# A change to a kernel

A Trainium2 kernel in Tile for eight cores. Each change is traced through the code before it is run; then its result is given, and at the end why.

## The inputs

From the reference program:

~~~python
kernel_name = 'mk_seq_postln_d1_jaxref_r4_91b065'
~~~

The reference program's inputs, by name, type and shape, before any split over the cores:

~~~text
L0_attn_hidden_states: bfloat16 [8, 1024, 256]
L0_attn_Wq: bfloat16 [256, 256]
L0_attn_bq: bfloat16 [256]
L0_attn_Wk: bfloat16 [256, 256]
L0_attn_bk: bfloat16 [256]
L0_attn_Wv: bfloat16 [256, 256]
L0_attn_bv: bfloat16 [256]
L0_attn_Wo: bfloat16 [256, 256]
L0_attn_bo: bfloat16 [256]
L0_ffn_ln1_g: bfloat16 [256]
L0_ffn_ln1_b: bfloat16 [256]
L0_ffn_w1: bfloat16 [1024, 256]
L0_ffn_b1: bfloat16 [1024]
L0_ffn_ln2_g: bfloat16 [1024]
L0_ffn_ln2_b: bfloat16 [1024]
L0_ffn_w2: bfloat16 [256, 1024]
L0_ffn_b2: bfloat16 [256]
~~~

## The kernel

This version passes the check below.

~~~python
from contextlib import ExitStack
import concourse.bass as bass
from concourse import mybir
from concourse.libnrt import (
    PhysicalAddress,
    get_dma_mask_from_physical,
    logical_to_physical_core_id,
)
ACT = mybir.ActivationFunctionType
ALU = mybir.AluOpType
AX = mybir.AxisListType
ENG = mybir.EngineType
BF16 = mybir.dt.bfloat16
F32 = mybir.dt.float32
EPS = 1e-5
CORES = ("core_a", "core_b", "hbm")
def input_shard_spec():
    return {
        "L0_attn_hidden_states": (CORES, None, None),
        "L0_ffn_w1": (CORES, None),
        "L0_ffn_w2": (None, CORES),
        "L0_ffn_ln2_g": (CORES,),
        "L0_ffn_ln2_b": (CORES,),
    }
def kernel(tc, ins, outs):
    nc = tc.nc
    out = outs[0]
    x = ins["L0_attn_hidden_states"]
    PE, DVE, SC, GP = nc.tensor, nc.vector, nc.scalar, nc.gpsimd
    with ExitStack() as ctx:
        cst = ctx.enter_context(tc.tile_pool(name="cst", bufs=1))
        wrk = ctx.enter_context(tc.tile_pool(name="wrk", bufs=3))
        ps_mm = ctx.enter_context(tc.tile_pool(name="psmm", bufs=8, space=bass.MemoryType.PSUM))
        def T(shape, dt, name):
            return cst.tile(shape, dt, name=name)
        def mm():
            return ps_mm.tile([128, 512], F32, name="mmps", tag="mm")
        def tpt():
            return ps_mm.tile([128, 2, 512], BF16, name="tpps", tag="mm")
        po_t = mm
        CHUNKS = [(0, 1), (1, 1), (2, 1), (3, 1), (4, 1), (5, 1), (6, 1), (7, 1)]
        NCH = len(CHUNKS)
        recv = [T([128, 8, n * 256], BF16, "recv%d" % k) for k, (_, n) in enumerate(CHUNKS)]
        sc_all = T([128, 8, 2], F32, "sc_all")
        t1_all = T([128, 8, 2, 128], BF16, "t1_all")
        t2c = T([128, 8, 258], BF16, "t2c")
        DVE.memset(t2c[:, :, 256:257], 1.0 / 1024.0)
        DVE.memset(t2c[:, :, 257:258], -1.0 / 1024.0)
        p4_all = T([128, 8, 4], F32, "p4_all")
        shared = [sc_all[:], t1_all[:], t2c[:], p4_all[:]] + [r[:] for r in recv]
        ctx.enter_context(tc.manual_schedule())
        cc = ctx.enter_context(
            tc.collective(replica_groups=[list(range(8))], shared_outs=shared, sems=4 + NCH))
        sem_sc, sem_t1, sem_t2, sem_p4 = cc.sems[0:4]
        sem_o = cc.sems[4:]
        def peer(arm, r):
            base = arm.logical - arm.logical % 8
            phys = logical_to_physical_core_id(base + r, arm.node_id_4)
            return PhysicalAddress.from_phys(phys, node_id=arm.node_id_4), phys
        def push(arm, dst, src, sem, r):
            pa, phys = peer(arm, r)
            mask = get_dma_mask_from_physical(arm.pa.phys, phys)
            cc.remote_dma(dst, src, remote_sem=sem, pid=pa.pnc, routing_id=pa.rid, dma_engine_mask=mask)
            return bin(mask).count("1")
        def push_all(arm, dst, src, sem):
            near, far = [], []
            cross = 0
            for d in range(8):
                pa, phys = peer(arm, d)
                mask = get_dma_mask_from_physical(arm.pa.phys, phys)
                one = bass.Dst(dst, rid=pa.rid, pnc=pa.pnc, write_sem=sem.sem)
                if mask == 0xFFFF:
                    near.append(one)
                else:
                    far.append(one)
                    cross |= mask
            assert len(near) == 4 and len(far) == 4 and bin(cross).count("1") == 8
            cc.remote_dma_fused([
                bass.RemoteDMATransfer(dma_engine_mask=0xFFFF & ~cross, src=bass.Src(src), dsts=near),
                bass.RemoteDMATransfer(dma_engine_mask=cross, src=bass.Src(src), dsts=far),
            ])
        x_sb = T([128, 8, 256], BF16, "x_sb")
        xv = x[0, :, :].rearrange("(p t) d -> p t d", t=8)
        wn = {nm: T([128, 2, 256], BF16, nm + "_n") for nm in ("Wk", "Wv", "Wq", "Wo")}
        wsh = T([128, 512], BF16, "wsh")
        def wload(eng, nm):
            eng.dma_start(wn[nm][:], ins["L0_attn_" + nm][:, :].rearrange("(c p) d -> p c d", p=128))
        warm = T([128, 128], BF16, "warm")
        DVE.memset(warm[:], 0.0)
        bpad = T([128, 256], BF16, "bpad")
        DVE.memset(bpad[:], 0.0)
        off = {}
        vrowa = T([128, 128], BF16, "vrowa")
        DVE.memset(vrowa[:], 0.0)
        vrowb = T([128, 128], BF16, "vrowb")
        DVE.memset(vrowb[:], 0.0)
        bvrow = T([128, 256], BF16, "bvrow")
        DVE.memset(bvrow[:], 0.0)
        def rows(dst, eng, lst):
            r0 = 0
            for nm, n in lst:
                eng.dma_start(dst[r0:r0 + n, :], ins[nm][:].rearrange("(c p) -> c p", p=128))
                off[nm] = r0
                r0 += n
        wload(nc.scalar, "Wk")
        nc.sync.dma_start(x_sb[:, 0:2, :], xv[:, 0:2, :])
        nc.scalar.dma_start(wsh[:, 256:512].rearrange("p (c h) -> p c h", c=2),
                            ins["L0_ffn_w2"][:, :].rearrange("(c p) h -> p c h", p=128))
        nc.sync.dma_start(wsh[:, 0:256], ins["L0_ffn_w1"][:, :])
        nc.sync.dma_start(x_sb[:, 2:4, :], xv[:, 2:4, :])
        nc.scalar.dma_start(bpad[0:1, :], ins["L0_attn_bk"][:].unsqueeze(0))
        nc.sync.dma_start(x_sb[:, 4:6, :], xv[:, 4:6, :])
        nc.sync.dma_start(x_sb[:, 6:8, :], xv[:, 6:8, :])
        rows(vrowa, nc.sync, [("L0_attn_bq", 2)])
        bo_b = T([128, 256], BF16, "bo_b")
        nc.sync.dma_start(bo_b[:], ins["L0_attn_bo"][:].partition_broadcast(128))
        wload(nc.sync, "Wq")
        nc.sync.dma_start(bvrow[0:1, :], ins["L0_attn_bv"][:].unsqueeze(0))
        wload(nc.sync, "Wv")
        wload(nc.sync, "Wo")
        rows(vrowb, nc.sync, [("L0_ffn_ln2_g", 1), ("L0_ffn_ln2_b", 1), ("L0_ffn_b2", 2), ("L0_ffn_ln1_g", 2),
                              ("L0_ffn_ln1_b", 2), ("L0_ffn_b1", 8)])
        SC.preload_act_table_set("natural_log_exp_and_others")
        ones = T([128, 128], BF16, "ones")
        DVE.memset(ones[:], 1.0)
        ones_f = T([128, 128], F32, "ones_f")
        DVE.memset(ones_f[:], 1.0)
        eps6 = T([128, 1], F32, "eps6")
        DVE.memset(eps6[:], 1e-6)
        inv1024 = T([128, 1], BF16, "inv1024")
        DVE.memset(inv1024[:], 1.0 / 1024.0)
        ident = T([128, 128], BF16, "ident")
        GP.memset(ident[:], 0.0)
        GP.affine_select(out=ident[:], in_=ident[:], compare_op=ALU.not_equal, fill=1.0, base=0,
                         pattern=[[-1, 128]], channel_multiplier=1)
        hm8 = T([128, 8], BF16, "hm8")
        GP.memset(hm8[:], 1.0)
        GP.affine_select(out=hm8[:], in_=hm8[:], compare_op=ALU.is_ge, fill=0.0, base=0,
                         pattern=[[-16, 8]], channel_multiplier=1)
        GP.affine_select(out=hm8[:], in_=hm8[:], compare_op=ALU.is_ge, fill=0.0, base=15,
                         pattern=[[16, 8]], channel_multiplier=-1)
        dsel = T([128, 1152], BF16, "dsel")
        GP.memset(dsel[:], 0.0)
        wkT = T([128, 2, 256], BF16, "wkT")
        wvT = T([128, 2, 256], BF16, "wvT")
        wqT = T([128, 2, 256], BF16, "wqT")
        woT = T([128, 2, 256], BF16, "woT")
        xT = T([128, 2, 1024], BF16, "xT")
        k_sb = T([128, 8, 256], BF16, "k_sb")
        q_sb = T([128, 2, 1024], BF16, "q_sb")
        def w_transpose(nm, dst, ev):
            tp = tpt()
            for dc in range(2):
                for c in range(2):
                    PE.transpose(tp[:, dc, c * 128:(c + 1) * 128], wn[nm][:, c, dc * 128:(dc + 1) * 128], ident[:])
            if ev is None:
                return tp
            ev(dst[:], tp[:, :, 0:256])
        def x_transpose(pr, ev):
            tp = tpt()
            for tt in range(2):
                for dc in range(2):
                    PE.transpose(tp[:, dc, tt * 128:(tt + 1) * 128],
                                 x_sb[:, pr * 2 + tt, dc * 128:(dc + 1) * 128], ident[:])
            ev(xT[:, :, pr * 256:(pr + 1) * 256], tp[:, :, 0:256])
        kps, fr, fe = {}, {}, {}
        def k_proj(pr):
            pk = mm()
            kps[pr] = pk
            for tt in range(2):
                t = pr * 2 + tt
                sl = slice(t * 128, (t + 1) * 128)
                o = pk[:, tt * 256:(tt + 1) * 256]
                PE.matmul(o, xT[:, 0, sl], wkT[:, 0, :], start=True, stop=False)
                PE.matmul(o, xT[:, 1, sl], wkT[:, 1, :], start=False, stop=False)
                PE.matmul(o, ones[:], bpad[:], start=False, stop=True)
        def f_exp(key):
            fe[key] = wrk.tile([128, 512], BF16, name="fe")
            SC.activation(fe[key][:], fr[key][0][:], ACT.Exp, scale=fr[key][1])
        def k_relu(pr, eng=SC):
            r = wrk.tile([128, 512], F32, name="fr")
            if eng is SC:
                SC.activation(r[:], kps[pr][:], ACT.Relu, scale=-1.0)
            else:
                DVE.tensor_scalar(r[:], kps[pr][:], 0.0, None, ALU.min)
            fr[pr] = (r, -1.0 if eng is SC else 1.0)
        def k_max(pr):
            DVE.scalar_tensor_tensor(out=k_sb[:, pr * 2:pr * 2 + 2, :].rearrange("p t d -> p (t d)"), in0=kps[pr][:],
                                     scalar=1.0, in1=fe[pr][:], op0=ALU.add, op1=ALU.max)
        hps = mm()
        ksps = mm()
        def h_acc(pr):
            for tt in range(2):
                t = pr * 2 + tt
                for g in range(2):
                    PE.matmul(ksps[:, g:g + 1], k_sb[:, t, g * 128:(g + 1) * 128], ones[:, 0:1],
                              start=(t == 0 and g == 0), stop=(t == 7), skip_group_check=True)
                for c in range(2):
                    PE.matmul(hps[:, c * 256:(c + 1) * 256], x_sb[:, t, c * 128:(c + 1) * 128], k_sb[:, t, :],
                              start=(t == 0 and c == 0), stop=(t == 7), skip_group_check=True)
        qps = {}
        def q_proj(n, g):
            pq = mm()
            qps[n, g] = pq
            ns = slice(n * 512, (n + 1) * 512)
            gs = slice(g * 128, (g + 1) * 128)
            for dc in range(2):
                PE.matmul(pq[:], wqT[:, dc, gs], xT[:, dc, ns], start=(dc == 0), stop=(dc == 1))
        def q_relu(n, g, eng=SC):
            r = wrk.tile([128, 512], F32, name="fr")
            p = qps[n, g]
            if eng is SC:
                SC.activation(r[:], p[:], ACT.Relu, scale=-1.0, bias=nbq[:, g:g + 1])
            else:
                DVE.tensor_scalar(r[:], p[:], bq[:, g:g + 1], 0.0, ALU.add, ALU.min)
            fr[n, g] = (r, -1.0 if eng is SC else 1.0)
        def q_max(n, g):
            DVE.scalar_tensor_tensor(out=q_sb[:, g, n * 512:(n + 1) * 512], in0=qps[n, g][:], scalar=bq1[:, g:g + 1],
                                     in1=fe[n, g][:], op0=ALU.add, op1=ALU.max)
        absum = T([128, 2], F32, "absum")
        junk = T([128, 256], BF16, "junk")
        sc_send = T([128, 2], F32, "sc_send")
        cmat = T([128, 2, 256], BF16, "cmat")
        hm = T([128, 8, 16], BF16, "hm")
        hmf = hm[:].rearrange("p a b -> p (a b)")
        emat = T([128, 4, 16, 16], BF16, "emat")
        emv = emat[:].rearrange("p c (g b) i -> p c g (b i)", g=2)
        nhalf = T([128, 8], F32, "nhalf")
        cola = T([128, 4], F32, "cola")
        colb = T([128, 16], F32, "colb")
        nbq = T([128, 2], F32, "nbq")
        bq1 = T([128, 2], F32, "bq1")
        bq = cola[:, 0:2]
        ksb = T([128, 2], BF16, "ksb")
        krow = T([128, 256], BF16, "krow")
        DVE.memset(krow[:], 0.0)
        xb = T([128, 8, 256], BF16, "xb")
        lnb = T([128, 1], BF16, "lnb")
        def col(nm, i=0, n=1):
            return colb[:, off[nm] + i:off[nm] + i + n]
        ksum = T([128, 2], F32, "ksum")
        h_sb = T([128, 2, 256], BF16, "h_sb")
        kvm = T([128, 2, 128], BF16, "kvm")
        m_sb = T([128, 2, 256], BF16, "m_sb")
        qn = T([128, 2, 1024], BF16, "qn")
        s2 = T([128, 2], F32, "s2")
        delta = T([128, 2], F32, "delta")
        thr = T([128, 2], F32, "thr")
        nthr = T([128, 2], F32, "nthr")
        gd = T([128, 1], F32, "gd")
        thi = T([128, 512], BF16, "thi")
        tlo = T([128, 512], BF16, "tlo")
        tq = T([128, 512], BF16, "tq")
        t1s = T([128, 2, 128], BF16, "t1s")
        t2s = T([128, 256], BF16, "t2s")
        t2raw = T([128, 256], BF16, "t2raw")
        p4s = T([128, 4], F32, "p4s")
        hn = T([128, 8, 256], BF16, "hn")
        xc = T([128, 8, 256], F32, "xc")
        hT = T([128, 2, 1024], BF16, "hT")
        st = T([128, 8, 6], F32, "st")
        mv = T([128, 8, 2], F32, "mv")
        rin = T([128, 2, 8], F32, "rin")
        rr = T([128, 2, 8], F32, "rr")
        rho = T([128, 8], F32, "rho")
        s4 = T([128, 4], F32, "s4")
        ccol = T([128, 4], BF16, "ccol")
        crow = T([128, 256], F32, "crow")
        t2f = T([128, 256], BF16, "t2f")
        py = {}
        sc4 = T([128, 4, 2], F32, "sc4")
        sc2 = T([128, 2, 2], F32, "sc2")
        def scales():
            GP.tensor_tensor(out=sc4[:], in0=sc_all[:, 0:4, :], in1=sc_all[:, 4:8, :], op=ALU.add)
            GP.tensor_tensor(out=sc2[:], in0=sc4[:, 0:2, :], in1=sc4[:, 2:4, :], op=ALU.add)
            GP.tensor_tensor(out=s2[:], in0=sc2[:, 0, :], in1=sc2[:, 1, :], op=ALU.add)
            GP.tensor_scalar(thr[:], s2[:], 0.5 / 262144.0, 0.5e-5, ALU.mult, ALU.max)
            GP.tensor_scalar(nthr[:], s2[:], -0.5 / 262144.0, -0.5e-5, ALU.mult, ALU.min)
            GP.tensor_scalar(delta[:], s2[:], 1.0 / 262144.0, 1e-5, ALU.mult, ALU.max)
        def quant(i, step):
            sl = slice(i * 256, (i + 1) * 256)
            w = wsh[:, sl]
            if step == 0:
                GP.tensor_scalar(thi[:, sl], w, thr[:, i:i + 1], None, ALU.is_gt)
            elif step == 1:
                GP.tensor_scalar(tlo[:, sl], w, nthr[:, i:i + 1], None, ALU.is_lt)
            else:
                GP.tensor_tensor(out=tq[:, sl], in0=thi[:, sl], in1=tlo[:, sl], op=ALU.subtract)
        def den(n):
            dn = mm()
            k = 0
            for g in range(2):
                for c in range(4):
                    o = c * 256 + g * 128
                    PE.matmul(dn[:, 0:128], dsel[:, o:o + 128], q_sb[:, g, (n * 4 + c) * 128:(n * 4 + c + 1) * 128],
                              start=(k == 0), stop=(k == 7))
                    k += 1
            return dn
        def den_act(dn):
            ln = wrk.tile([128, 128], F32, name="lnz")
            z = wrk.tile([128, 128], BF16, name="zz")
            SC.activation(ln[:], dn[:, 0:128], ACT.Ln, bias=eps6[:])
            SC.activation(z[:], ln[:], ACT.Exp, scale=-1.0)
            return z
        def normq(n, z, pr):
            zb = mm()
            for g in range(2):
                for cc_ in range(2):
                    o = g * 256 + cc_ * 128
                    PE.matmul(zb[:, o:o + 128], emv[:, pr * 2 + cc_, g, :], z[:], start=True, stop=True)
            ns = slice(n * 512 + pr * 256, n * 512 + (pr + 1) * 256)
            DVE.tensor_tensor(out=qn[:, :, ns], in0=q_sb[:, :, ns], in1=zb[:].rearrange("p (g t) -> p g t", g=2),
                              op=ALU.mult)
        def x_bo(t):
            GP.tensor_tensor(out=xb[:, t, :], in0=x_sb[:, t, :], in1=bo_b[:], op=ALU.add)
        def y_pre(pr):
            py[pr] = mm()
            PE.matmul(py[pr][:], ident[:], xb[:, pr * 2:pr * 2 + 2, :].rearrange("p t d -> p (t d)"),
                      start=True, stop=False, skip_group_check=True)
        def y_mm(pr):
            for tt in range(2):
                sl = slice((pr * 2 + tt) * 128, (pr * 2 + tt + 1) * 128)
                o = py[pr][:, tt * 256:(tt + 1) * 256]
                for g in range(2):
                    PE.matmul(o, qn[:, g, sl], m_sb[:, g, :], start=False, stop=(g == 1), skip_group_check=True)
        def yt(t):
            return py[t // 2][:, (t % 2) * 256:(t % 2) * 256 + 256]
        def y_var(*ts):
            for t in ts:
                DVE.bn_stats(st[:, t, :], yt(t))
            for t in ts:
                DVE.bn_aggr(mv[:, t, :], st[:, t, :])
        def y_norm(t):
            DVE.tensor_scalar(hn[:, t, :], yt(t), mv[:, t, 0:1], rr[:, 1, t:t + 1], ALU.subtract, ALU.mult)
        def h_tr(n, engs, keep=0):
            for dc in range(2):
                tp = tpt()
                for i in range(4):
                    PE.transpose(tp[:, 0, i * 128:(i + 1) * 128], hn[:, n * 4 + i, dc * 128:(dc + 1) * 128], ident[:])
                    for _ in range(keep if dc == 0 and i < 3 else 0):
                        PE.matmul(keep_ps[:, 0:128], warm[:], warm[:], start=True, stop=True)
                o = hT[:, dc, n * 512:(n + 1) * 512]
                if engs[dc] is SC:
                    SC.activation(o, tp[:, 0, :], ACT.Identity,
                                  scale=col("L0_ffn_ln1_g", dc), bias=col("L0_ffn_ln1_b", dc))
                else:
                    DVE.tensor_scalar(o, tp[:, 0, :], col("L0_ffn_ln1_g", dc), col("L0_ffn_ln1_b", dc),
                                      ALU.mult, ALU.add)
        def r_pow(ts):
            n = ts.stop - ts.start
            DVE.tensor_scalar(rin[:, 1, ts], mv[:, ts, 1], 1.0 + EPS, EPS * EPS, ALU.mult, ALU.add)
            GP.tensor_tensor(out=rr[:, 1, ts], in0=rin[:, 1, ts], in1=nhalf[:, 0:n], op=ALU.pow)
            DVE.tensor_scalar(rin[:, 0, ts], mv[:, ts, 1], EPS, None, ALU.add)
        def rho_pow(ts):
            n = ts.stop - ts.start
            GP.tensor_tensor(out=rr[:, 0, ts], in0=rin[:, 0, ts], in1=nhalf[:, 0:n], op=ALU.pow)
            GP.tensor_tensor(out=rho[:, ts], in0=rin[:, 1, ts], in1=rr[:, 1, ts], op=ALU.mult)
            GP.tensor_tensor(out=rho[:, ts], in0=rho[:, ts], in1=rr[:, 0, ts], op=ALU.mult)
        def x1_mul(t):
            GP.tensor_tensor(out=xc[:, t, :], in0=hn[:, t, :], in1=rho[:, t:t + 1].to_broadcast([128, 256]), op=ALU.mult)
        def x1_add(t):
            GP.tensor_tensor(out=xc[:, t, :], in0=xc[:, t, :], in1=crow[:], op=ALU.add)
        def x1_res(t):
            DVE.scalar_tensor_tensor(out=xc[:, t, :], in0=hn[:, t, :], scalar=rho[:, t:t + 1], in1=crow[:],
                                     op0=ALU.mult, op1=ALU.add)
        def warm_up(n):
            wps = mm()
            for _ in range(n):
                PE.matmul(wps[:, 0:128], warm[:], warm[:], start=True, stop=True)
            return wps
        warm_up(22)
        w_transpose("Wk", wkT, DVE.tensor_copy)
        x_transpose(0, DVE.tensor_copy)
        for i in range(2):
            SC.activation(junk[:], wsh[:, i * 256:(i + 1) * 256], ACT.Abs, accum_out=absum[:, i:i + 1])
        x_transpose(1, DVE.tensor_copy)
        k_proj(0)
        pa = mm()
        PE.matmul(pa[:, 0:2], ones_f[:], absum[:], start=True, stop=True)
        DVE.tensor_copy(sc_send[:], pa[:, 0:2])
        GP.memset(cmat[:], -1.0 / 256.0)
        for c in range(2):
            GP.affine_select(out=cmat[:, c, :], in_=cmat[:, c, :], compare_op=ALU.not_equal,
                             fill=1.0 - 1.0 / 256.0, base=c * 128, pattern=[[-1, 256]], channel_multiplier=1)
        GP.tensor_copy(hm[:], hm8[:].unsqueeze(2).to_broadcast([128, 8, 16]))
        GP.memset(nhalf[:], -0.5)
        for arm in tc.SwitchCoreId([ENG.Pool], n=256):
            push_all(arm, sc_all[:, arm.logical % 8, :], sc_send[:], sem_sc)
        GP.tensor_copy(emat[:], ident[:].rearrange("p (c r) -> p c r", r=32)[:, :, 0:16].unsqueeze(3)
                       .to_broadcast([128, 4, 16, 16]))
        cc.wait_inc(sem_sc, 64, acquire=[sc_all[:]])
        x_transpose(2, DVE.tensor_copy)
        k_relu(0)
        k_proj(1)
        f_exp(0)
        k_relu(1)
        x_transpose(3, DVE.tensor_copy)
        k_proj(2)
        f_exp(1)
        k_max(0)
        w_transpose("Wq", wqT, DVE.tensor_copy)
        k_relu(2, DVE)
        k_proj(3)
        k_relu(3)
        f_exp(2)
        f_exp(3)
        for t in range(3):
            x_bo(t)
        tpv = tpt()
        PE.transpose(tpv[:, 0, 0:128], vrowa[:], ident[:])
        DVE.tensor_copy(cola[:], tpv[:, 0, 0:4])
        DVE.tensor_scalar(nbq[:], cola[:, 0:2], -1.0, None, ALU.mult)
        DVE.tensor_scalar(bq1[:], cola[:, 0:2], 1.0, None, ALU.add)
        k_max(1)
        q_proj(0, 0)
        q_relu(0, 0)
        q_proj(0, 1)
        f_exp((0, 0))
        h_acc(0)
        h_acc(1)
        k_max(2)
        k_max(3)
        q_relu(0, 1, DVE)
        f_exp((0, 1))
        scales()
        for k in range(3):
            quant(0, k)
        q_max(0, 0)
        h_acc(2)
        h_acc(3)
        DVE.tensor_copy(ksum[:], ksps[:, 0:2])
        DVE.tensor_copy(ksb[:], ksum[:])
        for g in range(2):
            SC.activation(
                dsel[:].rearrange("p (c r) -> p c r", r=288)[:, :, g * 136:g * 136 + 8],
                hm8[:].unsqueeze(1).to_broadcast([128, 4, 8]), ACT.Copy, scale=ksum[:, g:g + 1])
        SC.copy(h_sb[:].rearrange("p c d -> p (c d)"), hps[:])
        wv_ps = w_transpose("Wv", wvT, None)
        pkr = mm()
        for g in range(2):
            PE.matmul(pkr[0:1, g * 128:(g + 1) * 128], ksb[:, g:g + 1], ident[:], start=True, stop=True)
        wo_ps = w_transpose("Wo", woT, None)
        q_max(0, 1)
        DVE.tensor_copy(wvT[:], wv_ps[:, :, 0:256])
        SC.copy(krow[0:1, :], pkr[0:1, 0:256])
        dn0 = den(0)
        z0 = den_act(dn0)
        SC.copy(woT[:], wo_ps[:, :, 0:256])
        pkv = mm()
        for g in range(2):
            gs = slice(g * 128, (g + 1) * 128)
            for dc in range(2):
                PE.matmul(pkv[:, gs], wvT[:, dc, gs], h_sb[:, dc, gs], start=(dc == 0), stop=False)
            PE.matmul(pkv[:, gs], bvrow[:, gs], krow[:, gs], start=False, stop=True)
        for g in range(2):
            DVE.tensor_tensor(out=kvm[:, g, :], in0=pkv[:, g * 128:(g + 1) * 128], in1=hmf, op=ALU.mult)
        q_proj(1, 0)
        tp = tpt()
        for dc in range(2):
            PE.transpose(tp[:, dc, 0:128], tq[:, dc * 128:(dc + 1) * 128], ident[:])
        PE.transpose(tp[:, 0, 128:256], vrowb[:], ident[:])
        DVE.tensor_copy(t1s[:], tp[:, :, 0:128])
        DVE.tensor_copy(colb[:], tp[:, 0, 128:144])
        normq(0, z0, 0)
        y_pre(0)
        pm = mm()
        for g in range(2):
            PE.matmul(pm[:, g * 256:(g + 1) * 256], kvm[:, g, :], woT[:, g, :], start=True, stop=True)
        SC.copy(m_sb[:].rearrange("p g d -> p (g d)"), pm[:])
        q_relu(1, 0)
        x_bo(3)
        for k in range(3):
            quant(1, k)
        normq(0, z0, 1)
        for arm in tc.SwitchCoreId([ENG.Pool], n=256):
            push_all(arm, t1_all[:, arm.logical % 8, :, :], t1s[:], sem_t1)
        x_bo(4)
        x_bo(5)
        f_exp((1, 0))
        q_proj(1, 1)
        q_relu(1, 1)
        y_pre(1)
        y_mm(0)
        y_mm(1)
        DVE.tensor_tensor(out=gd[:], in0=col("L0_ffn_ln2_g"), in1=delta[:, 1:2], op=ALU.mult)
        DVE.tensor_copy(lnb[:], col("L0_ffn_ln2_b"))
        y_var(0, 1)
        r_pow(slice(0, 2))
        p2 = mm()
        for c in range(2):
            PE.matmul(p2[:, 0:256], tq[:, 256 + c * 128:256 + (c + 1) * 128], cmat[:, c, :], start=(c == 0), stop=(c == 1))
        SC.copy(t2raw[:], p2[:, 0:256])
        SC.activation(t2s[:], p2[:, 0:256], ACT.Identity, scale=gd[:])
        f_exp((1, 1))
        SC.preload_act_table_set("gelu_and_others")
        pp = mm()
        for c in range(2):
            PE.matmul(pp[:, c:c + 1], t2raw[:, c * 128:(c + 1) * 128], lnb[:], start=True, stop=True)
        for c in range(2):
            PE.matmul(pp[:, 2 + c:3 + c], t2s[:, c * 128:(c + 1) * 128], inv1024[:], start=True, stop=True)
        y_var(2, 3)
        r_pow(slice(2, 4))
        DVE.tensor_copy(p4s[:], pp[:, 0:4])
        for arm in tc.SwitchCoreId([ENG.Pool], n=256):
            push_all(arm, p4_all[:, arm.logical % 8, :], p4s[:], sem_p4)
        rho_pow(slice(0, 4))
        x_bo(6)
        x_bo(7)
        warm_up(12)
        y_pre(2)
        keep_ps = warm_up(4)
        for t in range(4):
            y_norm(t)
        h_tr(0, (SC, DVE), 3)
        for t in range(4):
            x1_mul(t)
        cc.wait_inc(sem_t1, 64, acquire=[t1_all[:]])
        cc.wait_inc(sem_p4, 64, acquire=[p4_all[:]])
        gT = T([128, 8, 1024], BF16, "gT")
        g2 = T([128, 8, 1024], BF16, "g2")
        osb = [T([128, n * 256], BF16, "osb%d" % k) for k, (_, n) in enumerate(CHUNKS)]
        nv = T([128, 8], F32, "nv")
        vv = T([128, 8], F32, "vv")
        rs = T([128, 8], F32, "rs")
        sz = T([128, 8], F32, "sz")
        rf = T([128, 8], F32, "rf")
        def ffn1(n, j):
            ns = slice(n * 512, (n + 1) * 512)
            pf = mm()
            for dc in range(2):
                PE.matmul(pf[:], t1_all[:, j, dc, :], hT[:, dc, ns], start=(dc == 0), stop=(dc == 1))
            SC.activation(gT[:, j, ns], pf[:], ACT.Gelu, scale=delta[:, 0:1], bias=col("L0_ffn_b1", j))
        def g_sq(n, j, eng):
            ns = slice(n * 512, (n + 1) * 512)
            if eng is SC:
                SC.activation(g2[:, j, ns], gT[:, j, ns], ACT.Square)
            else:
                eng.tensor_tensor(out=g2[:, j, ns], in0=gT[:, j, ns], in1=gT[:, j, ns], op=ALU.mult)
        po = {}
        def ffn2(t, js):
            if t not in po:
                po[t] = mm()
            p = po[t]
            sl = slice(t * 128, (t + 1) * 128)
            for j in js:
                PE.matmul(p[:, 0:258], gT[:, j, sl], t2c[:, j, 0:258], start=(j == 0), stop=(j == 7), skip_group_check=True)
                PE.matmul(p[:, 258:259], g2[:, j, sl], t2c[:, j, 256:257], start=False, stop=(j == 7), skip_group_check=True)
        zbuf = {}
        zt1 = {}
        for t in range(4, 8):
            zt1[t] = T([128, 257], F32, "zt1_%d" % t)
            DVE.memset(zt1[t][:, 256:257], 16.0 * EPS ** 0.5)
        def tail_nv(t, p):
            c = slice(t, t + 1)
            DVE.tensor_scalar(nv[:, c], p[:, 256:257], p[:, 257:258], p[:, 258:259], ALU.mult, ALU.add)
            DVE.tensor_scalar(vv[:, c], nv[:, c], EPS, EPS, ALU.add, ALU.max)
            GP.tensor_tensor(out=rs[:, c], in0=vv[:, c], in1=nhalf[:, 0:1], op=ALU.pow)
        def tail_z(t, p):
            c = slice(t, t + 1)
            zbuf[t] = wrk.tile([128, 256], F32, name="zt")
            DVE.scalar_tensor_tensor(out=zbuf[t][:], in0=p[:, 0:256], scalar=rs[:, c], in1=xc[:, t, :],
                                     op0=ALU.mult, op1=ALU.add)
        def tail_sq(t):
            c = slice(t, t + 1)
            jk = wrk.tile([128, 256], F32, name="jk2")
            DVE.tensor_tensor_reduce(out=jk[:], in0=zbuf[t][:], in1=zbuf[t][:], scale=1.0 / 256.0, scalar=EPS,
                                     op0=ALU.mult, op1=ALU.add, accum_out=sz[:, c])
            GP.tensor_tensor(out=rf[:, c], in0=sz[:, c], in1=nhalf[:, 0:1], op=ALU.pow)
        def tail_z2(t, p):
            c = slice(t, t + 1)
            DVE.scalar_tensor_tensor(out=zt1[t][:, 0:256], in0=p[:, 0:256], scalar=rs[:, c], in1=xc[:, t, :],
                                     op0=ALU.mult, op1=ALU.add)
            jk = wrk.tile([128, 257], F32, name="jk3")
            SC.activation(jk[:], zt1[t][:], ACT.Square, scale=0.0625, accum_out=sz[:, c])
            GP.tensor_tensor(out=rf[:, c], in0=sz[:, c], in1=nhalf[:, 0:1], op=ALU.pow)
        def tail_c2(t):
            SC.activation(osb[t][:], zt1[t][:, 0:256], ACT.Copy, scale=rf[:, t:t + 1])
            ship(t)
        def tail_c(t):
            c = slice(t, t + 1)
            k = [i for i, (a, n) in enumerate(CHUNKS) if a <= t < a + n][0]
            o = (t - CHUNKS[k][0]) * 256
            DVE.tensor_scalar(osb[k][:, o:o + 256], zbuf[t][:], rf[:, c], None, ALU.mult)
        ov = out[:, :, :].rearrange("r (p t) d -> p r t d", t=8)
        def ship(k):
            t0, n = CHUNKS[k]
            ts = slice(t0, t0 + n)
            for arm in tc.SwitchCoreId([ENG.Pool, ENG.SP], n=256):
                r = arm.logical % 8
                if r:
                    push(arm, recv[k][:, r, :], osb[k][:], sem_o[k], 0)
                else:
                    cc.wait_entry_barrier(synchronizes=[recv[k][:]])
                    nc.sync.dma_start(ov[:, 0, ts, :], osb[k][:].rearrange("p (t d) -> p t d", t=n))
                    total = sum(bin(get_dma_mask_from_physical(peer(arm, s)[1], arm.pa.phys)).count("1")
                                for s in range(1, 8))
                    cc.wait_inc(sem_o[k], total, acquire=[recv[k][:]])
                    nc.sync.dma_start(ov[:, 1:8, ts, :], recv[k][:, 1:8, :].rearrange("p r (t d) -> p r t d", t=n))
        def gather_t2():
            DVE.tensor_reduce(out=s4[:], in_=p4_all[:].rearrange("p r f -> p f r"), op=ALU.add, axis=AX.X)
            DVE.scalar_tensor_tensor(out=ccol[:, 0:2], in0=s4[:, 0:2], scalar=delta[:, 1:2],
                                     in1=col("L0_ffn_b2", 0, 2), op0=ALU.mult, op1=ALU.add)
            DVE.tensor_copy(ccol[:, 2:4], s4[:, 2:4])
            pb = mm()
            for qi in range(2):
                for c in range(2):
                    PE.matmul(pb[:, qi * 256:(qi + 1) * 256],
                              ccol[:, qi * 2 + c:qi * 2 + c + 1].to_broadcast([128, 128]), cmat[:, c, :],
                              start=(c == 0), stop=(c == 1))
            return pb
        def send_t2(pb):
            DVE.tensor_tensor(out=t2f[:], in0=t2s[:], in1=pb[:, 256:512], op=ALU.subtract)
            SC.copy(crow[:], pb[:, 0:256])
            for arm in tc.SwitchCoreId([ENG.Pool], n=256):
                push_all(arm, t2c[:, arm.logical % 8, 0:256], t2f[:], sem_t2)
            cc.wait_inc(sem_t2, 64, acquire=[t2c[:]])
        ffn1(0, 0)
        pb = gather_t2()
        q_max(1, 0)
        ffn1(0, 1)
        send_t2(pb)
        q_max(1, 1)
        ffn1(0, 2)
        ffn1(0, 3)
        g_sq(0, 0, SC)
        dn1 = den(1)
        zr = T([128, 128], F32, "zr")
        z1 = T([128, 128], BF16, "z1")
        DVE.tensor_scalar(zr[:], dn1[:, 0:128], 1e-6, None, ALU.add)
        DVE.reciprocal(out=zr[:], in_=zr[:])
        DVE.tensor_copy(z1[:], zr[:])
        for t in range(4):
            x1_add(t)
        ffn1(0, 4)
        g_sq(0, 1, SC)
        ffn1(0, 5)
        ffn1(0, 6)
        normq(1, z1, 0)
        normq(1, z1, 1)
        g_sq(0, 2, GP)
        g_sq(0, 3, GP)
        y_pre(3)
        ffn1(0, 7)
        y_mm(2)
        y_var(4, 5)
        r_pow(slice(4, 6))
        y_mm(3)
        g_sq(0, 4, SC)
        y_var(6, 7)
        r_pow(slice(6, 8))
        y_norm(4)
        y_norm(5)
        rho_pow(slice(4, 8))
        y_norm(6)
        y_norm(7)
        def tail(t):
            if t < 8:
                tail_nv(t, po[t])
            if 0 <= t - 1 < 8:
                tail_z(t - 1, po[t - 1])
                tail_sq(t - 1)
            if 0 <= t - 2 < 8:
                tail_c(t - 2)
                for k, (t0, n) in enumerate(CHUNKS):
                    if t0 + n - 1 == t - 2:
                        ship(k)
        g_sq(0, 5, SC)
        g_sq(0, 6, SC)
        g_sq(0, 7, SC)
        for j in range(4):
            for t in range(4):
                ffn2(t, [j])
        ffn2(0, range(4, 8))
        ffn2(1, range(4, 8))
        h_tr(1, (SC, DVE))
        tail_nv(0, po[0])
        ffn2(2, range(4, 8))
        tail_nv(1, po[1])
        tail_z(0, po[0])
        tail_sq(0)
        ffn1(1, 0)
        ffn2(3, [4, 5])
        ffn1(1, 1)
        g_sq(1, 0, SC)
        x1_res(4)
        tail_nv(2, po[2])
        tail_z(1, po[1])
        tail_c(0)
        ship(0)
        tail_sq(1)
        ffn2(3, [6, 7])
        ffn1(1, 2)
        g_sq(1, 1, DVE)
        tail_nv(3, po[3])
        tail_z(2, po[2])
        tail_c(1)
        ship(1)
        tail_sq(2)
        ffn2(4, [0])
        ffn2(5, [0])
        ffn1(1, 3)
        g_sq(1, 2, SC)
        x1_res(5)
        tail_z(3, po[3])
        tail_c(2)
        ship(2)
        tail_sq(3)
        ffn2(4, [1])
        ffn2(5, [1])
        ffn1(1, 4)
        g_sq(1, 3, DVE)
        tail_c(3)
        ship(3)
        x1_res(6)
        x1_res(7)
        ffn2(4, [2])
        ffn2(5, [2])
        ffn1(1, 5)
        g_sq(1, 4, SC)
        ffn2(4, [3])
        ffn2(5, [3])
        ffn1(1, 6)
        g_sq(1, 5, DVE)
        ffn2(4, [4])
        ffn2(5, [4])
        ffn1(1, 7)
        g_sq(1, 6, DVE)
        g_sq(1, 7, DVE)
        ffn2(4, range(5, 8))
        tail_nv(4, po[4])
        ffn2(5, range(5, 8))
        tail_nv(5, po[5])
        tail_z2(4, po[4])
        ffn2(6, range(8))
        tail_z2(5, po[5])
        tail_c2(4)
        tail_nv(6, po[6])
        tail_c2(5)
        ffn2(7, range(8))
        tail_z2(6, po[6])
        tail_nv(7, po[7])
        tail_c2(6)
        tail_z2(7, po[7])
        tail_c2(7)
~~~

## The check

Each version is built for the chip and then run in the instruction-level simulator with its race detector on. The run must end, and the outputs must be finite and agree with the reference within bounds. A version can fail by a data race, a semaphore race, a deadlock, NaN or inf, wrong values, a read of memory that it has not written, or a refusal by the build. The simulator fills memory that was never written with NaN and refuses most reads of bytes that still belong to an earlier tile. Tile gives a tile its slot at its first write; tiles of one tag take their slots in the order in which the code first writes them, while other ready work may be reordered; a deadlock over slots is found when the kernel is built.

## Change 1, to the kernel above

~~~diff
--- before.py
+++ after.py
@@ -462,10 +462,11 @@
         DVE.tensor_copy(t1s[:], tp[:, :, 0:128])
         DVE.tensor_copy(colb[:], tp[:, 0, 128:144])
         normq(0, z0, 0)
-        y_pre(0)
         pm = mm()
         for g in range(2):
             PE.matmul(pm[:, g * 256:(g + 1) * 256], kvm[:, g, :], woT[:, g, :], start=True, stop=True)
+        y_pre(0)
+        y_pre(1)
         SC.copy(m_sb[:].rearrange("p g d -> p (g d)"), pm[:])
         q_relu(1, 0)
         x_bo(3)
@@ -477,15 +478,14 @@
         x_bo(4)
         x_bo(5)
         f_exp((1, 0))
-        q_proj(1, 1)
-        q_relu(1, 1)
-        y_pre(1)
         y_mm(0)
         y_mm(1)
         DVE.tensor_tensor(out=gd[:], in0=col("L0_ffn_ln2_g"), in1=delta[:, 1:2], op=ALU.mult)
         DVE.tensor_copy(lnb[:], col("L0_ffn_ln2_b"))
         y_var(0, 1)
         r_pow(slice(0, 2))
+        q_proj(1, 1)
+        q_relu(1, 1)
         p2 = mm()
         for c in range(2):
             PE.matmul(p2[:, 0:256], tq[:, 256 + c * 128:256 + (c + 1) * 128], cmat[:, c, :], start=(c == 0), stop=(c == 1))
@@ -545,6 +545,18 @@
             for j in js:
                 PE.matmul(p[:, 0:258], gT[:, j, sl], t2c[:, j, 0:258], start=(j == 0), stop=(j == 7), skip_group_check=True)
                 PE.matmul(p[:, 258:259], g2[:, j, sl], t2c[:, j, 256:257], start=False, stop=(j == 7), skip_group_check=True)
+        def ffn2m(ts, js):
+            for j in js:
+                for t in ts:
+                    if t not in po:
+                        po[t] = mm()
+                    PE.matmul(po[t][:, 0:258], gT[:, j, t * 128:(t + 1) * 128], t2c[:, j, 0:258],
+                              start=(j == 0), stop=(j == 7), skip_group_check=True)
+        def ffn2s(ts, js):
+            for j in js:
+                for t in ts:
+                    PE.matmul(po[t][:, 258:259], g2[:, j, t * 128:(t + 1) * 128], t2c[:, j, 256:257],
+                              start=False, stop=(j == 7), skip_group_check=True)
         zbuf = {}
         zt1 = {}
         for t in range(4, 8):
@@ -574,7 +586,7 @@
             SC.activation(jk[:], zt1[t][:], ACT.Square, scale=0.0625, accum_out=sz[:, c])
             GP.tensor_tensor(out=rf[:, c], in0=sz[:, c], in1=nhalf[:, 0:1], op=ALU.pow)
         def tail_c2(t):
-            SC.activation(osb[t][:], zt1[t][:, 0:256], ACT.Copy, scale=rf[:, t:t + 1])
+            DVE.tensor_scalar(osb[t][:], zt1[t][:, 0:256], rf[:, t:t + 1], None, ALU.mult)
             ship(t)
         def tail_c(t):
             c = slice(t, t + 1)
@@ -673,16 +685,17 @@
         ffn2(0, range(4, 8))
         ffn2(1, range(4, 8))
         h_tr(1, (SC, DVE))
+        x1_res(4)
+        x1_res(5)
         tail_nv(0, po[0])
+        tail_nv(1, po[1])
         ffn2(2, range(4, 8))
-        tail_nv(1, po[1])
+        ffn1(1, 0)
         tail_z(0, po[0])
         tail_sq(0)
-        ffn1(1, 0)
         ffn2(3, [4, 5])
         ffn1(1, 1)
         g_sq(1, 0, SC)
-        x1_res(4)
         tail_nv(2, po[2])
         tail_z(1, po[1])
         tail_c(0)
@@ -696,48 +709,51 @@
         tail_c(1)
         ship(1)
         tail_sq(2)
-        ffn2(4, [0])
-        ffn2(5, [0])
+        ffn2m((4, 5), [0])
+        ffn2s((4, 5), [0])
         ffn1(1, 3)
         g_sq(1, 2, SC)
-        x1_res(5)
         tail_z(3, po[3])
         tail_c(2)
         ship(2)
         tail_sq(3)
-        ffn2(4, [1])
-        ffn2(5, [1])
+        ffn2m((4, 5), [1, 2])
         ffn1(1, 4)
-        g_sq(1, 3, DVE)
+        g_sq(1, 3, SC)
+        ffn2s((4, 5), [1])
+        ffn2m((4, 5), [3])
+        ffn1(1, 5)
+        g_sq(1, 4, DVE)
         tail_c(3)
         ship(3)
+        g_sq(1, 5, DVE)
+        ffn2s((4, 5), [2, 3])
+        ffn2m((4, 5), [4])
+        ffn1(1, 6)
         x1_res(6)
+        g_sq(1, 6, SC)
+        ffn2m((4, 5), [5])
+        ffn1(1, 7)
         x1_res(7)
-        ffn2(4, [2])
-        ffn2(5, [2])
-        ffn1(1, 5)
-        g_sq(1, 4, SC)
-        ffn2(4, [3])
-        ffn2(5, [3])
-        ffn1(1, 6)
-        g_sq(1, 5, DVE)
-        ffn2(4, [4])
-        ffn2(5, [4])
-        ffn1(1, 7)
-        g_sq(1, 6, DVE)
         g_sq(1, 7, DVE)
-        ffn2(4, range(5, 8))
+        ffn2s((4, 5), [4, 5])
+        ffn2m((6,), [0, 1, 2])
+        ffn2m((4,), [6, 7])
+        ffn2s((4,), [6, 7])
         tail_nv(4, po[4])
-        ffn2(5, range(5, 8))
+        ffn2m((5,), [6, 7])
+        ffn2s((5,), [6, 7])
         tail_nv(5, po[5])
         tail_z2(4, po[4])
-        ffn2(6, range(8))
+        ffn2m((6,), range(3, 8))
+        ffn2s((6,), range(8))
         tail_z2(5, po[5])
+        tail_nv(6, po[6])
         tail_c2(4)
-        tail_nv(6, po[6])
         tail_c2(5)
-        ffn2(7, range(8))
         tail_z2(6, po[6])
+        ffn2m((7,), range(8))
+        ffn2s((7,), range(8))
         tail_nv(7, po[7])
         tail_c2(6)
         tail_z2(7, po[7])
~~~

### Trace

1. The diff, hunk by hunk.
- Hunk 1: `y_pre(0)` moves behind the `pm` matmuls and `y_pre(1)` is placed right after it, ahead of the `m_sb` copy. Touches `py[0]`, `py[1]`, `pm` (PSUM tag "mm", 8 slots) and `xb` slices 0 to 3.
- Hunk 2: the old `y_pre(1)` is dropped; `q_proj(1, 1)` and `q_relu(1, 1)` move behind `r_pow(slice(0, 2))`. Touches `qps[1,1]`, tag "mm", and the `wrk` tile "fr".
- Hunk 3: new `ffn2m` (columns 0:258) and `ffn2s` (column 258), on `po[t]`, `gT`, `g2`, `t2c`.
- Hunk 4: `tail_c2` scales on DVE instead of SC; writes `osb[t]`, reads `zt1[t]`, `rf`.
- Hunk 5: `x1_res(4)`, `x1_res(5)`, `tail_nv(1)` and `ffn1(1, 0)` move.
- Hunk 6: the second half of FFN is reordered with `ffn2m`/`ffn2s`; `g_sq` engines change; `po[6]` opens earlier.

2. Hunk 1, slots of tag "mm". The first writes now run pkv, q(1,0), tp, zb, pm, py0, py1, zb2, and later q(1,1), p2, pp. When py1 is first written, the tiles whose last reader is still to come in the code are q(1,0), which is read by `q_max(1, 0)` much later, then pm, read by the following `SC.copy`, and py0. That is three, with py1 the fourth of 8. At q(1,1) the held ones are q(1,0), py0, py1 and itself. At p2 it is five, at pp at most six. No allocation waits on a reader that comes after it, so slots close.

3. Hunk 1, operands of `y_pre(0)`. It reads `xb[:, 0:2, :]`. The writers are `for t in range(3): x_bo(t)`, which stands just after `f_exp(3)`: trips t=0, 1, 2 write `xb[:, 0, :]`, `xb[:, 1, :]`, `xb[:, 2, :]`. Both slices are written earlier in the code. Closed.

4. Hunk 1, operands of `y_pre(1)`. With pr=1 the moving operand is `xb[:, pr * 2:pr * 2 + 2, :]`, that is `xb[:, 2:4, :]`, slices 2 and 3. Slice 2 comes from the last trip of the loop. Who writes slice 3? The calls of `x_bo` in the whole kernel are the `range(3)` loop, `x_bo(3)`, `x_bo(4)`, `x_bo(5)`, `x_bo(6)` and `x_bo(7)`. In the new text the order is:
`y_pre(0)`, `y_pre(1)`, `SC.copy(m_sb...)`, `q_relu(1, 0)`, `x_bo(3)`.
So the matmul that reads slice 3 is traced before the only instruction that writes it. In the old text `y_pre(1)` stood after `x_bo(3)`, `x_bo(4)` and `x_bo(5)`.

5. Can anything else have filled `xb[:, 3, :]`? `xb = T([128, 8, 256], BF16, "xb")` is a `cst` tile with its own name and no memset; `krow` just above it has one, `xb` has not. No DMA names it. Can dependency tracking put `x_bo(3)` first? Dependencies follow the traced order: a write that comes after a read of the same bytes is a write-after-read, so `x_bo(3)` on GP is made to wait for the PE matmul. The order is therefore wrong on every schedule, and it is ordered, so no data race arises from it. It is not a cycle either: the PE read waits on slices already written, and GP waits on the PE.

6. Consequence. Slice 3 holds 256 bf16 columns per partition of never-written memory, which the simulator has filled with NaN. `PE.matmul(py[1][:], ident[:], xb...)` sums over 128 partitions, so columns 256:512 of `py[1]` would be NaN even where `ident` is zero. The read itself is the first event; NaN in token tile 3 (`yt(3)`, then `bn_stats`, `hn`) only follows from it.

7. Hunk 2: `q_proj(1, 1)` reads `wqT` and `xT`, written long before. `q_relu(1, 1)` writes `fr[1,1]` ahead of `f_exp((1, 1))`, which still follows the `t2s` activation. `y_mm(0)` and `y_mm(1)` read `qn` 0:512, written by `normq(0, z0, 0)` and `normq(0, z0, 1)`, both ahead, and `m_sb`. Closed apart from step 4.

8. Hunk 3, accumulation flags. For each t, `ffn2m` at j=0 has `start=True`; by the Trainium skill's PSUM page that clears the bits of the whole 2 KiB bank on the quadrants written and sets those of columns 0:258. Column 258's bit is clear, so the first `ffn2s` matmul, j=0 with `start=False`, overwrites, and the rest add. Each t has its own bank, and `ffn2m` j=0 precedes `ffn2s` j=0 for t = 4, 5, 6, 7. Sound.

9. Hunk 6, producers against reads. `ffn2m((4, 5), [1, 2])` follows `ffn1(1, 2)` and `ffn1(1, 3)`; `[3]` follows `ffn1(1, 4)`; `[4]` follows `ffn1(1, 5)`; `[5]` follows `ffn1(1, 6)`; `[6, 7]` follows `ffn1(1, 7)`. For `g2`: `ffn2s [1]` follows `g_sq(1, 1, DVE)`, `[2, 3]` follows `g_sq(1, 2)` and `g_sq(1, 3)`, `[4, 5]` follows both, `[6, 7]` follows `g_sq(1, 7, DVE)`. j coverage: for t=4 and t=5 each of 0 to 7 appears once in both helpers; t=6 takes [0,1,2] then 3 to 7; t=7 takes all 8. Closed.

10. Hunk 6, slots: when `po[6]` opens, `po[4]` and `po[5]` are held, `po[0]` to `po[3]` have had `tail_z` traced, so three of 8. Closed.

11. Hunks 4 and 5: `DVE.tensor_scalar(osb[t][:], zt1[t][:, 0:256], rf[:, t:t + 1], None, ALU.mult)` has the form already used in `tail_c`: SBUF operands and a [P,1] pointer scalar. `rf[:, t]` is written in `tail_z2(t)`, traced before each `tail_c2(t)`. `x1_res(4)` and `x1_res(5)` read `hn`, `rho` after `rho_pow(slice(4, 8))`, and `crow`, written in `send_t2`. Closed.

12. Weighing. One fault, certain on every schedule: `y_pre(1)` reads `xb[:, 3, :]` before `x_bo(3)` writes it. Everything else closes. The forecast is a read of never-written memory at that matmul; NaN in `py[1]` is the later form of the same fault.

Verdict before the run: it reads memory that it has not written, or goes out of bounds (chance of passing: 3 in 100).

### Result

The version read memory that it had not written, or went out of bounds.

~~~text
concourse.bass_interp.WorkerFailure: Worker process crashed during simulation: 1 (exit code 1), 2 (exit code 1), 3 (exit code 1), 4 (exit code 1), 5 (exit code 1), 6 (exit code 1), 7 (exit code 1), 8 (exit code 1)
Worker 1 raised RuntimeError: Attempt to read data for sbuf tensor xb_202 (id: 57) accessed memory that's partially uninitialized
(The other workers' errors are in this exception's `raised`, and on stderr.)
~~~

## Trying a fix

Step 4 found this fault. The message's `xb_202` (id 57) is the tile `xb`, and "partially uninitialized" fits its `xb[:, 2:4, :]` operand: slice 2 written, slice 3 not. The repair must trace `x_bo(3)` ahead of `y_pre(1)`, which stays early.

~~~diff
--- before.py
+++ after.py
@@ -466,9 +466,9 @@
         for g in range(2):
             PE.matmul(pm[:, g * 256:(g + 1) * 256], kvm[:, g, :], woT[:, g, :], start=True, stop=True)
+        x_bo(3)
         y_pre(0)
         y_pre(1)
         SC.copy(m_sb[:].rearrange("p g d -> p (g d)"), pm[:])
         q_relu(1, 0)
-        x_bo(3)
         for k in range(3):
             quant(1, k)
~~~

`x_bo(3)` needs only `x_sb` and `bo_b`, both loaded at the top, so slice 3 is written before `y_pre(1)` reads it. No Pool instruction stands between its old and new place, so the Pool order is unchanged and no new wait cycle arises. PSUM slots do not change; pairs 2 and 3 of `y_pre` still follow `x_bo(4)` to `x_bo(7)`. What remains is a fault in the reordered second half that this crash hid; its slots, flags and producers recount cleanly. Chance of passing: 92 in 100.

The patched version passed the check.

The run confirms that slice 3 is now filled before `y_pre(1)` reads it, in the simulator; the patched version was not run on a chip. It is a cure that keeps all of the change and adds no order beyond the needed one: `y_pre(1)` waits for `x_bo(3)`. The Pool order is unchanged. The code shows no second place to mend. The other hunks passed together, none tested alone.

## Why change 1 failed

The deciding rule is in the check's text: a version can fail by a read of memory that it has not written, and the read of slice 3 by the matmul of `y_pre(1)` is such a read. Dependencies follow the traced order, so a later write waits for the early read and cannot supply it.

In the first kernel the call stood behind `x_bo(3)`, which writes slice 3; that protected it.

A chip would be harmed (not run): by the code, whatever lay in slice 3 would be summed into `py[1]` columns 256:512 and spoil token tile 3.

The trace in hindsight. The forecast was right. Step 4 decided it by listing the `x_bo` calls, and step 5 excluded another writer of `xb`. Recounted, the slots in steps 2 and 10, the j coverage in step 9 and the columns in step 6 agree with the code. The failing run itself settles only the early read. The patched version, which still carries the FFN reordering, the flags of step 8 and the DVE scaling of step 11, passed, so those closures held in the simulator.

To carry over. When an instruction that reads a slice of a tile is moved earlier, list the calls that write each index of that slice and confirm that, for every index, the write whose value the read needs is still traced before it, including indices outside the first loop.
